# A change to a kernel

A Trainium2 kernel in Tile. Each change is traced through the code before it is run; then its result is given, and at the end why.

## The inputs

From the reference program:

~~~python
kernel_name = 'mk_conv_preact_d4_conv_nhwc128_e787d1'
~~~

The reference program's inputs, by name, type and shape:

~~~text
x: float32 [2, 128, 128, 128]
L0_conv_Wq: float32 [128, 128]
L0_conv_bq: float32 [128]
L0_conv_Wk: float32 [128, 128]
L0_conv_bk: float32 [128]
L0_conv_Wv: float32 [128, 128]
L0_conv_bv: float32 [128]
L0_conv_Wp: float32 [128, 128]
L0_conv_bp: float32 [128]
L0_conv_bias_table: float32 [2209, 4]
L1_conv_w1: float32 [128, 128, 16, 2]
L1_conv_w2: float32 [128, 128, 16, 2]
L1_conv_ff_w0: float32 [128, 512]
L1_conv_ff_b0: float32 [512]
L1_conv_ff_w1: float32 [512, 128]
L1_conv_ff_b1: float32 [128]
L1_conv_ln_g: float32 [128]
L1_conv_ln_b: float32 [128]
L2_conv_Wf: float32 [128, 128]
L2_conv_bf: float32 [128]
L2_conv_Wi: float32 [128, 128]
L2_conv_bi: float32 [128]
L2_conv_Wd: float32 [128, 128]
L2_conv_bd: float32 [128]
L2_conv_A_real: float32 [64, 7, 7]
L2_conv_A_imag: float32 [64, 7, 7]
L2_conv_B_real: float32 [64, 7, 7]
L2_conv_B_imag: float32 [64, 7, 7]
L3_conv_W_in: float32 [512, 128]
L3_conv_conv_w: float32 [256, 1, 3, 3]
L3_conv_conv_b: float32 [256]
L3_conv_x_proj_w: float32 [4, 40, 256]
L3_conv_dt_proj_w: float32 [4, 256, 8]
L3_conv_dt_proj_b: float32 [4, 256]
L3_conv_A_logs: float32 [1024, 16]
L3_conv_Ds: float32 [1024]
L3_conv_ln_w: float32 [256]
L3_conv_ln_b: float32 [256]
L3_conv_W_out: float32 [128, 256]
~~~

## The kernel

This version passes the check below. Parts that the changes do not touch are left out, as marked.

~~~python
import math
from contextlib import ExitStack, contextmanager
import numpy as np
import concourse.bass as bass
import concourse.tile as tile
from concourse import mybir
F32 = mybir.dt.float32
AF = mybir.ActivationFunctionType
ALU = mybir.AluOpType
PSUM = bass.MemoryType.PSUM
DRAM = bass.MemoryType.DRAM
P = 128
NB = 2
C = 128
HW = 128
# ... lines 16 to 20 left out
class Consts:
    def __init__(self, ctx, tc, ins):
        nc = tc.nc
        pool = ctx.enter_context(tc.tile_pool(name="consts", bufs=1))
        self.ident = pool.tile([P, P], F32, name="ident")
        nc.sync.dma_start(self.ident, ins["c_ident"])
# ... lines 27 to 32 left out
def rsqrt_of(nc, out, in_, eps, mhalf):
    nc.gpsimd.tensor_scalar(out, in_, eps, None, ALU.add)
    nc.gpsimd.tensor_tensor(out, out, mhalf, ALU.pow)
def group_affine(tc, cs, small, psum, stats, scale, shift, tag, ps_tag="gn_ps"):
# ... lines 37 to 44 left out
    nc.vector.tensor_tensor(dev, mv[:, 0:1], mean, ALU.subtract)
    var = small.tile([P, 1], F32, name=f"gn_var_{tag}", tag="gn_var")
    nc.vector.scalar_tensor_tensor(var, dev, dev, mv[:, 1:2], ALU.mult, ALU.add)
# ... lines 48 to 52 left out
    nc.vector.tensor_scalar(shift, mean, scale, -1.0, ALU.mult, ALU.mult)
def halves_affine(tc, cs, small, psum, stats, scale, shift, tag):
# ... lines 55 to 59 left out
    nc.vector.tensor_tensor(low, cs.group[:, 0:half], cs.group[:, half:P], ALU.add)
    nc.vector.tensor_scalar(low, low, 0.5, None, ALU.mult)
# ... lines 62 to 65 left out
    def grouped(a, name):
        ps = psum.tile([P, 512], F32, name=f"hn_{name}_ps_{tag}", tag=f"hn_{name}_ps")
        nc.tensor.matmul(ps[:, 0:2], mat, a, start=True, stop=True)
        out = small.tile([P, 2], F32, name=f"hn_{name}_{tag}", tag=f"hn_{name}")
        nc.vector.tensor_copy(out, ps[:, 0:2])
# ... lines 71 to 78 left out
    nc.vector.tensor_tensor(dev, mv[:, :, 0], mean, ALU.subtract)
    nc.vector.tensor_tensor(dev, dev, dev, ALU.mult)
    nc.vector.tensor_tensor(dev, dev, mv[:, :, 1], ALU.add)
# ... lines 82 to 84 left out
    nc.vector.tensor_scalar(shift, mean, scale, -1.0, ALU.mult, ALU.mult)
# ... lines 86 to 104 left out
def layer0(tc, cs, ins, x, x1, stats1):
# ... lines 106 to 111 left out
    with ExitStack() as ctx:
# ... lines 113 to 115 left out
        two = pool("l0_two", 2)
        three = pool("l0_three", 3)
        ps_s = pool("l0_ps_s", 1, space=PSUM)
        ps_t = pool("l0_ps_t", 2, space=PSUM)
        ps_o = pool("l0_ps_o", 1, space=PSUM)
        ps_m = pool("l0_ps_m", 1, space=PSUM)
        wt = {}
        for k in ("q", "k", "v", "p"):
            wt[k] = w.tile([P, P], F32, name=f"w{k}T")
            nc.sync.dma_start(wt[k], ins[f"w{k}T"])
# ... lines 126 to 132 left out
        for h in range(NH):
            for r in range(4):
                for a in range(2):
# ... lines 136 to 140 left out
                    p0 = 96 - 32 * r
                    nc.scalar.dma_start(bias[p0 : p0 + 32, h, a], src)
# ... lines 143 to 146 left out
        rowps = ps_m.tile([P, 512], F32, name="rowps", tag="misc")
        nc.tensor.matmul(rowps[:, 0:P], bvx, wt["p"], start=True, stop=True)
        rowb = w.tile([P, P], F32, name="rowb")
        nc.vector.tensor_tensor(rowb, rowps[:, 0:P], bprow, ALU.add)
        def turned(a):
            return a.rearrange("p (a q) -> p a q", q=P)[:, :, ::-1]
# ... lines 153 to 160 left out
        def stats_group(b, blk, g, ps, tag):
            xl = stats[b, blk]
            tps = ps.tile([P, 4, P], F32, name=f"xt_{b}_{blk}_{g}", tag=tag)
            for j in range(4):
                nc.tensor.transpose(tps[:, j, :], xl[:, 4 * g + j, :], cs.ident)
            nc.vector.bn_stats(stats[b][:, blk * 2 + g, :], tps.rearrange("p a b -> p (a b)"))
        def normalise(b):
            sc = one.tile([P, 1], F32, name=f"sc0_{b}", tag=f"sc0_{b}")
            sh = one.tile([P, 1], F32, name=f"sh0_{b}", tag=f"sh0_{b}")
            group_affine(tc, cs, two, ps_m, stats[b], sc, sh, f"l0_{b}", "misc")
# ... lines 171 to 181 left out
        def strip_group(b, k, half, g, ps, tag):
            xl, flip = xs_[b, k, half]
            sc, sh = affine[b]
            tps = ps.tile([P, 4, P], F32, name=f"xq_{b}_{k}_{half}_{g}", tag=tag)
            for j in range(4):
                r = 4 * g + j
                nc.tensor.transpose(tps[:, j, :], xl[:, 7 - r if flip else r, :], cs.ident)
            r = 8 * half + 4 * g
            for n in range(2):
                src = tps.rearrange("p r (c n w) -> p c r n w", n=2, w=HS)[:, :, :, n]
                dst = xs_[b, k][:, n : n + NW, r : r + 4, HS * (1 - n) : HS * (2 - n)]
                nc.vector.tensor_scalar(dst, src, sc, sh, ALU.mult, ALU.add)
# ... lines 194 to 199 left out
        def keys(b, k, j):
# ... lines 201 to 203 left out
            kps = ps_m.tile([P, 512], F32, name=f"kps_{b}_{k}_{j}", tag="misc")
# ... lines 205 to 208 left out
            nc.vector.tensor_scalar(
                kc[b, k].rearrange("p a r c -> p (a r c)")[:, cols], kps[:, 0:384],
                bcol["k"], None, ALU.add,
            )
        def strip_now(b, k):
            for half in range(2):
                strip_load(b, k, half)
                for g in range(2):
                    strip_group(b, k, half, g, ps_t, "tps")
# ... lines 218 to 220 left out
        def values(b, k, j):
# ... lines 222 to 225 left out
            vps = ps_m.tile([P, 512], F32, name=f"vps_{b}_{k}_{j}", tag="misc")
# ... lines 227 to 231 left out
            (nc.scalar.copy if j % 2 else nc.vector.tensor_copy)(
# ... lines 233 to 235 left out
        held = {}
        def residual(m):
            b, wh, ww = wins[m]
            r0, c0 = wh * WS, ww * WS
            v = held.setdefault(m, {})
# ... lines 241 to 245 left out
            nc.gpsimd.tensor_tensor(
                xres, xres, rowb.unsqueeze(1).to_broadcast([P, 2, C]), ALU.add
            )
            v["xres"] = xres
        def queries(m):
            b, wh, ww = wins[m]
            v = held.setdefault(m, {})
            qps = ps_m.tile([P, 512], F32, name=f"qps_{m}", tag="misc")
# ... lines 254 to 264 left out
            nc.vector.tensor_scalar(
                turned(qT), qps[:, 0:256].rearrange("p (a q) -> p a q", q=P),
                bcol["q"], qscale, ALU.add, ALU.mult,
            )
            v["qT"] = qT
        def scores(u, g):
# ... lines 271 to 274 left out
            for h in range(NH):
# ... lines 276 to 281 left out
                v["sps", qt, g].append(sps)
        def biased(u, g, h):
# ... lines 284 to 292 left out
            nc.vector.tensor_tensor_reduce(
                blocks(v["s", qt][:, h, 512 * g : 512 * g + 512]), blocks(v["sps", qt, g][h]),
                bias[:, h, :, r0 : r0 + WS, :].rearrange("p a r c -> p a (r c)"),
                op0=ALU.add, op1=ALU.min, scale=-1.0, scalar=3.0e38,
# ... lines 297 to 308 left out
        def turn(u, c):
            m, qt = divmod(u, 2)
            h, g = divmod(c, 2)
            v = held[m]
            if c == 0:
                v["pT", qt] = two.tile([P, NH, 8, P], F32, name=f"pT_{u}", tag="pT")
            tps = ps_t.tile([P, 4, P], F32, name=f"tps_{u}_{c}", tag="tps")
            for j in range(4):
                k0 = (4 * g + j) * P
                nc.tensor.transpose(tps[:, j, :], v["s", qt][:, h, k0 : k0 + P], cs.ident)
            dst = v["pT", qt][:, h, 4 * g : 4 * g + 4, :]
            if g == 0 and h < 3:
                nc.vector.tensor_copy(dst, tps)
            else:
                nc.scalar.copy(dst, tps)
# ... lines 324 to 349 left out
        def spread(m):
            v = held[m]
            rps = ps_m.tile([P, 512], F32, name=f"rps_{m}", tag="misc")
            for qt in range(2):
                nc.tensor.transpose(
                    rps[:, qt * P : (qt + 1) * P], v["recx"][:, qt, :], cs.ident
                )
            rT = two.tile([P, 256], F32, name=f"rT_{m}", tag="rT")
            nc.scalar.copy(rT, rps[:, 0:256])
            v["rT"] = rT
        def weighted(m):
            v = held[m]
            aT = two.tile([P, 256], F32, name=f"aT_{m}", tag="aT")
            nc.vector.tensor_tensor(
                turned(aT), v["ops"].rearrange("p (a q) -> p a q", q=P),
                v["rT"].rearrange("p (a q) -> p a q", q=P), ALU.mult,
            )
            v["aT"] = aT
        def project(m):
# ... lines 369 to 371 left out
            pps = ps_m.tile([P, 512], F32, name=f"pps_{m}", tag="misc")
# ... lines 373 to 378 left out
            nc.vector.tensor_tensor(
                xo, pps[:, 0:256].rearrange("p (a c) -> p a c", c=C), v["xres"], ALU.add
# ... lines 381 to 386 left out
        def measure(m):
            b, wh, ww = wins[m]
            v = held.pop(m)
            xps = ps_m.tile([P, 512], F32, name=f"xps_{m}", tag="misc")
            for qt in range(2):
                nc.tensor.transpose(xps[:, qt * P : (qt + 1) * P], v["xo"][:, qt, :], cs.ident)
            nc.vector.bn_stats(stats1[b][:, wh * NW + ww, :], xps[:, 0:256])
        def background(u):
# ... lines 395 to 398 left out
            if k <= NW:
                if t in (0, 2):
                    strip_load(b, k, t // 2)
                if 1 <= t <= 4:
                    strip_group(b, k, (t - 1) // 2, (t - 1) % 2, ps_m, "misc")
# ... lines 404 to 407 left out
            if b + 1 < NB:
                if k <= NW:
# ... lines 410 to 413 left out
                    if 12 <= t:
                        j = t - 12
                        stats_group(b + 1, 2 * wh + j // 2, j % 2, ps_m, "misc")
                else:
# ... lines 418 to 421 left out
                    if 1 <= t <= 4:
                        stats_group(b + 1, 14 + (t - 1) // 2, (t - 1) % 2, ps_m, "misc")
# ... lines 424 to 427 left out
                    if 7 <= t <= 10:
                        strip_group(b + 1, 0, (t - 7) // 2, (t - 7) % 2, ps_m, "misc")
# ... lines 430 to 440 left out
        slots = 2 * len(wins)
        with in_order(tc):
            for blk in range(16):
                stats_load(0, blk)
                for g in range(2):
                    stats_group(0, blk, g, ps_t, "tps")
# ... lines 447 to 454 left out
            for u in range(-1, slots + 3):
                m, qt = divmod(u, 2)
                live = 0 <= u < slots
                ahead = 0 <= u + 1 < slots
# ... lines 459 to 475 left out
                for i in range(4):
                    if ahead:
                        biased(u + 1, 0, i)
                    if live:
                        turn(u, i)
# ... lines 481 to 484 left out
                if live:
                    turn(u, 4)
                if ahead:
                    scores(u + 1, 1)
                for i in range(4):
                    if ahead:
                        biased(u + 1, 1, i)
                    if live and i < 3:
                        turn(u, 5 + i)
# ... lines 494 to 498 left out
                if second:
                    spread(m)
# ... lines 501 to 511 left out
def layer1(tc, cs, ins, x1, x2, stats1, stats2):
    nc = tc.nc
    NM, NCOMP, HID = 16, 32, 512
    with ExitStack() as ctx:
# ... lines 516 to 524 left out
        for d in range(2):
            t = w.tile([P, 4096], F32, name=f"wsp{d}")
            nc.scalar.dma_start(t, ins[f"L1_conv_w{d + 1}"].rearrange("i o k r -> i (o k r)"))
            wsp.append(t.rearrange("i (o k r) -> i o k r", k=NM, r=2))
# ... lines 529 to 540 left out
        with tc.tile_pool(name="l1_gn_ps", bufs=1, space=PSUM) as gps:
# ... lines 542 to 544 left out
        nc.vector.tensor_scalar(sh0, sh, math.sqrt(HW), None, ALU.mult)
        for b in range(NB):
            gts = []
            with tc.tile_pool(name=f"l1_x_{b}", bufs=3) as xpool, \
                 tc.tile_pool(name=f"l1_f_{b}", bufs=2) as fpool, \
                 tc.tile_pool(name=f"l1_psa_{b}", bufs=2, space=PSUM) as psa:
                for d in range(2):
                    f = fpool.tile([P, 48, HW], F32, name=f"f_{b}_{d}", tag="f")
                    for blk in range(8):
                        n0 = blk * 16
                        xl = xpool.tile([P, 16, C], F32, name=f"xd_{b}_{d}_{blk}", tag="xd")
# ... lines 556 to 570 left out
                    nc.vector.tensor_scalar(f[:, 0, :], f[:, 0, :], sh0[:, b : b + 1], None, ALU.add)
# ... lines 572 to 584 left out
                    for g in range(8):
                        tps = psa.tile([P, 4, P], F32, name=f"gtp_{b}_{d}_{g}", tag="gtps")
                        for j in range(4):
                            n0 = 4 * (4 * g + j)
                            nc.tensor.transpose(
                                tps[:, j, :], gm[:, n0 : n0 + 4, :].rearrange("o n k -> o (n k)"), cs.ident
                            )
                        if g % 2:
                            nc.vector.tensor_copy(gt[:, 4 * g : 4 * g + 4, :], tps)
                        else:
                            nc.scalar.copy(gt[:, 4 * g : 4 * g + 4, :], tps)
                    gts.append(gt)
            with tc.tile_pool(name=f"l1_acc_{b}", bufs=1) as accp, \
                 tc.tile_pool(name=f"l1_m_{b}", bufs=2) as mp, \
                 tc.tile_pool(name=f"l1_psb_{b}", bufs=2, space=PSUM) as psb, \
                 tc.tile_pool(name=f"l1_psc_{b}", bufs=1, space=PSUM) as psc:
                acc = accp.tile([P, HW, HW], F32, name=f"acc_{b}")
                for d in (1, 0):
                    for g in range(32):
# ... lines 604 to 607 left out
                        if d == 1:
                            nc.scalar.copy(
                                acc[:, :, 4 * g : 4 * g + 4].rearrange("o h w -> o w h"), ips
                            )
                        else:
                            part = acc[:, 4 * g : 4 * g + 4, :]
                            nc.vector.tensor_tensor(part, part, ips, ALU.add)
                for tb in range(32):
# ... lines 616 to 633 left out
                    nc.vector.tensor_tensor(h2, ops, wide(rows["ff_b1"]), ALU.add)
# ... lines 635 to 641 left out
                    for r in range(4):
                        nc.vector.tensor_scalar(
                            h2[:, r, :], h2[:, r, :], mv[:, r, 0:1], rstd[:, r : r + 1],
                            ALU.subtract, ALU.mult,
                        )
                    nc.gpsimd.tensor_tensor(xr, xr, wide(rows["ln_b"]), ALU.add)
                    nc.vector.tensor_tensor(h2, h2, wide(rows["ln_g"]), ALU.mult)
                    xo = mp.tile([P, 4, C], F32, name=f"xo1_{t}", tag="xo1")
                    nc.vector.tensor_tensor(xo, h2, xr, ALU.add)
                    xps = psc.tile([P, 4, P], F32, name=f"xps1_{t}", tag="xps1")
                    for r in range(4):
                        nc.tensor.transpose(xps[:, r, :], xo[:, r, :], cs.ident)
# ... lines 654 to 656 left out
                    nc.scalar.copy(xT, xps)
                    nc.sync.dma_start(x2[b, :, 512 * tb : 512 * tb + 512], xT)
def layer2(tc, cs, ins, x2, x3, stats2, stats3):
    nc = tc.nc
    HC = C // 2
    N = 512
    STEPS = HW * HW // (2 * N)
    with ExitStack() as ctx:
# ... lines 665 to 667 left out
        two = pool("l2_two", 2)
# ... lines 669 to 671 left out
        for j, k in enumerate("fid"):
            nc.scalar.dma_start(wcat[:, j, :], ins[f"L2_conv_W{k}"])
            h = ins[f"L2_conv_b{k}"]
            for p0 in (0, HC):
                nc.scalar.dma_start(
                    bcol[p0 : p0 + HC, j, :], bass.AP(h.tensor, h.offset, [[1, HC], [HC, 2]])
# ... lines 678 to 683 left out
        nc.vector.tensor_scalar(minus, cs.ident, -1.0, None, ALU.mult)
        ker = w.tile([P, 2, 2, HC], F32, name="ker")
        nc.gpsimd.memset(ker, 0.0)
        for j, k in enumerate("AB"):
# ... lines 688 to 693 left out
            nc.vector.tensor_scalar(ker[64:113, j, 1, :], ker[64:113, j, 1, :], -1.0, None, ALU.mult)
# ... lines 695 to 697 left out
        with tc.tile_pool(name="l2_gn_ps", bufs=1, space=PSUM) as gps:
            for b in range(NB):
# ... lines 700 to 703 left out
                for r in range(2):
                    cols = slice(r * HC, (r + 1) * HC)
                    for p0 in (0, HC):
                        nc.tensor.matmul(
                            aps[p0 : p0 + HC, r, :], cs.ident[:, cols], st, start=True, stop=True
                        )
                        for j in range(3):
                            nc.tensor.matmul(
                                bps[p0 : p0 + HC, j, r : r + 1], wcat[:, j, cols], st[:, 1:2],
# ... lines 713 to 715 left out
                nc.vector.tensor_tensor(bias[:, b], bcol, bps, ALU.add)
                nc.vector.tensor_scalar(bias[:, b, 0], bias[:, b, 0], 2.0, None, ALU.add)
                nc.vector.tensor_scalar(wg[:, b], wcat, st[:, 0:1], None, ALU.mult)
        ps_g = pool("l2_ps_g", 2, space=PSUM)
        ps_a = pool("l2_ps_a", 1, space=PSUM)
        ps_s = pool("l2_ps_s", 1, space=PSUM)
        halves = ((0, 0), (HC, 1))
        held = {}
# ... lines 724 to 730 left out
        def tile_of(i, name, shape, pl=one, tag=None):
            held.setdefault(i, {})[name] = t = pl.tile(shape, F32, name=f"{name}_{i}", tag=tag or f"l2{name}")
            return t
        D, W, H = [P, 2, NB, N], [P, NB, N], [P, N]
        def load(i):
            xT = tile_of(i, "xT", [P, NB, 2 * N], two)
            p0 = 2 * N * i
            for b in range(NB):
                nc.sync.dma_start(xT[:, b, :], x2[b, :, p0 : p0 + 2 * N])
            tab = tile_of(i, "tab", [P, 2 * N])
            nc.sync.dma_start(tab, ins["c_fft"][:, p0 : p0 + 2 * N])
        def load_halves(i):
            xh = tile_of(i, "xh", D, three)
            for q, h in halves:
                p0 = 2 * N * i + N * h
                for r in range(2):
                    nc.sync.dma_start(
                        xh[q : q + HC, r],
                        x2[:, r * HC : (r + 1) * HC, p0 : p0 + N].rearrange("b c n -> c b n"),
                    )
        def store(i):
            xh = held[i]["xh"]
            for q, h in halves:
                p0 = 2 * N * i + N * h
                for r in range(2):
                    nc.sync.dma_start(
                        x3[:, r * HC : (r + 1) * HC, p0 : p0 + N].rearrange("b c n -> c b n"),
                        xh[q : q + HC, r],
                    )
        def kernels(i, j, name):
            ps = tile_of(i, name, [P, 2, N], ps_a, "l2aps")
            for r in range(2):
                for q, h in halves:
                    nc.tensor.matmul(
                        ps[q : q + HC, r, :], ker[:, j, r, :], held[i]["tab"][:, h * N : (h + 1) * N],
                        start=True, stop=True,
                    )
            return ps
        def gate(i, j, r):
            ps = tile_of(i, f"g{j}{r}", W, ps_g, "l2gps")
            for b in range(NB):
                for q, h in halves:
                    nc.tensor.matmul(
                        ps[q : q + HC, b, :], wg[:, b, j, r * HC : (r + 1) * HC],
# ... lines 775 to 779 left out
        def front(i):
            h = lambda n: held[i][n]
            def a1():
                ps = kernels(i, 0, "aps")
                A.activation(tile_of(i, "sq", [P, 2, N]), ps, AF.Square)
            def a2():
                V.tensor_tensor(tile_of(i, "mag", H), h("sq")[:, 0], h("sq")[:, 1], ALU.add)
            def a3():
                A.activation(h("mag"), h("mag"), AF.Sqrt, bias=eps_col)
            def a4():
                V.tensor_scalar(tile_of(i, "rec", H), h("mag"), 1e-8, None, ALU.add)
# ... lines 791 to 794 left out
            def a7():
                V.scalar_tensor_tensor(h("rec"), h("mag"), 0.95, h("rec"), ALU.mult, ALU.mult)
            def a8():
                V.tensor_tensor(tile_of(i, "ar", [P, 2, N], two), h("aps"), over(h("rec"), 2), ALU.mult)
            def a9():
                A.activation(tile_of(i, "sq", [P, 2, N]), h("ar"), AF.Square)
            def a10():
                V.tensor_tensor(tile_of(i, "al", H, two), h("sq")[:, 0], h("sq")[:, 1], ALU.add)
                kernels(i, 1, "bps")
            def a11():
                A.copy(tile_of(i, "br", [P, 2, N]), h("bps"))
# ... lines 806 to 813 left out
            def d1(r):
                if r == 0:
                    tile_of(i, "e", D)
                gated(i, 2, r, h("e"), AF.Abs)
# ... lines 818 to 825 left out
            def d4(r):
                if r == 0:
                    tile_of(i, "up", D)
                A.activation(h("up")[:, r], h("e")[:, r], AF.Identity, bias=one_col)
            def d5(r):
                if r == 0:
                    tile_of(i, "ln", D)
                A.activation(h("ln")[:, r], h("up")[:, r], AF.Ln)
            def c5():
                V.scalar_tensor_tensor(h("e"), h("up"), -1.0, h("e"), ALU.add, ALU.subtract)
            def d6(r):
                ps = tile_of(i, f"sp{r}", W, ps_s, "l2sps")
                for b in range(NB):
                    nc.tensor.matmul(ps[:, b], cs.ident, h("s")[:, r, b], start=True, stop=False)
                    nc.tensor.matmul(ps[:, b], cs.ident, h("ln")[:, r, b], start=False, stop=False)
                    nc.tensor.matmul(ps[:, b], minus, h("e")[:, r, b], start=False, stop=True)
            def d7(r):
                V.scalar_tensor_tensor(h("ig")[:, r], h(f"sp{r}"), 0.1, h("ig")[:, r], ALU.mult, ALU.mult)
# ... lines 844 to 851 left out
            def v1():
                V.tensor_tensor(tile_of(i, "v", D, two), h("xn"), both(h("br")[:, 0]), ALU.mult)
            def v2():
                V.tensor_tensor(h("xn"), h("xn"), both(h("br")[:, 1]), ALU.mult)
            def v3():
                V.tensor_tensor(h("v")[:, 0], h("v")[:, 0], h("xn")[:, 1], ALU.subtract)
            def v4():
                V.tensor_tensor(h("v")[:, 1], h("v")[:, 1], h("xn")[:, 0], ALU.add)
            def v5():
                V.tensor_tensor(h("v"), h("v"), h("ig"), ALU.mult)
# ... lines 862 to 869 left out
        def back(i):
# ... lines 871 to 878 left out
            M, AD, SU = ALU.mult, ALU.add, ALU.subtract
            def last(r):
                ps = tile_of(i, f"xs{r}", W, ps_s, "l2sps")
                for n in range(NB):
                    nc.tensor.matmul(ps[:, n], cs.ident, v["xh"][:, r, n], start=True, stop=False)
                    nc.tensor.matmul(ps[:, n], cs.ident, v["hv"][:, r, n], start=False, stop=False)
                    nc.tensor.matmul(ps[:, n], cs.ident, v["m1"][:, r, n], start=False, stop=True)
                A.copy(v["xh"][:, r], ps)
            def measure(r):
                for n in range(NB):
                    V.bn_stats(stats3[n][:, r * STEPS + i, :], v[f"xs{r}"][:, n])
                if r == 1:
                    store(i)
# ... lines 892 to 951 left out
def layer3_conv(tc, cs, ins, x3, xs, xst, sc, sh):
# ... lines 953 to 955 left out
    with ExitStack() as ctx:
        pool = lambda name, bufs, **kw: ctx.enter_context(tc.tile_pool(name=name, bufs=bufs, **kw))
        w = pool("l3a_w", 1)
        two = pool("l3a_two", 2)
        three = pool("l3a_three", 3)
        ps_t = pool("l3a_ps_t", 2, space=PSUM)
        ps_z = pool("l3a_ps_z", 2, space=PSUM)
        ps_c = pool("l3a_ps_c", 2, space=PSUM)
# ... lines 964 to 971 left out
        nc.vector.tensor_tensor(
            cw, cw, win.unsqueeze(1).to_broadcast([P, most, 256]), ALU.mult
        )
        for b in range(NB):
            for hg in range(4):
# ... lines 977 to 985 left out
                while r < end:
# ... lines 987 to 991 left out
                    p0 = r - 32 * hg + 1
                    nc.scalar.activation(
                        xpad[:, p0 : p0 + n, 1:129], xl[:, 0:n, :], AF.Identity,
# ... lines 995 to 998 left out
                for e in range(2):
# ... lines 1000 to 1004 left out
                    for r in range(0, 34, 4):
# ... lines 1006 to 1011 left out
                        nc.scalar.copy(xz[:, r : r + n, 1:129], zps[:, 0:n, :])
                    xwe = three.tile([P, 4, 32, 32], F32, name=f"xw_{t}", tag="xw")
                    xw.append(xwe)
                    for g in range(4):
# ... lines 1016 to 1026 left out
                        for tap in range(MATS[e], TAPS):
                            dy, dx = tap // 3, tap % 3
                            r = 8 * g + dy
                            nc.vector.scalar_tensor_tensor(
                                acc, xz[:, r : r + 8, dx : dx + HW], cv[:, tap, e : e + 1],
                                cps if tap == MATS[e] else acc, ALU.mult, ALU.add,
                            )
                        nc.scalar.activation(
                            xwe[:, :, 8 * g : 8 * g + 8, :].rearrange("p g r w -> p r g w"),
                            acc.rearrange("p r (g w) -> p r g w", w=32),
                            AF.Silu, bias=cb[:, e : e + 1],
                        )
                for wg in range(4):
                    t = f"{b}_{hg}_{wg}"
                    xv = two.tile([P, 2, 32, 32], F32, name=f"xv_{t}", tag="xv")
                    for e in range(2):
                        nc.scalar.copy(xv[:, e], xw[e][:, wg].rearrange("p h w -> p w h"))
                        nc.sync.dma_start(
                            xs[0, b, hg, wg, :, e, :], xw[e][:, wg].rearrange("p h w -> p (h w)")
                        )
                        nc.sync.dma_start(
                            xs[1, b, hg, wg, :, e, :], xv[:, e].rearrange("p w h -> p (w h)")
                        )
                    xt = two.tile([P, 8, 256], F32, name=f"xt_{t}", tag="xt")
                    for g in range(4):
                        tps = ps_t.tile([P, 2, 2, P], F32, name=f"xtps_{t}_{g}", tag="x3t")
                        for j in range(2):
                            for e in range(2):
                                h0 = 4 * (2 * g + j)
                                nc.tensor.transpose(
                                    tps[:, j, e, :],
                                    xw[e][:, wg, h0 : h0 + 4, :].rearrange("p h w -> p (h w)"),
                                    cs.ident,
                                )
                        nc.scalar.copy(
                            xt[:, 2 * g : 2 * g + 2, :], tps.rearrange("p j e d -> p j (e d)")
                        )
                    nc.sync.dma_start(xst[b, hg, wg].rearrange("(t p) d -> p t d", p=P), xt)
def layer3_scan(tc, cs, ins, xs, xst, yc, ys):
    nc = tc.nc
    NS, DR, NX, T = 16, 8, 40, 512
    with ExitStack() as ctx:
        pool = lambda name, bufs, **kw: ctx.enter_context(tc.tile_pool(name=name, bufs=bufs, **kw))
        w = pool("l3b_w", 1)
        one = pool("l3b_one", 1)
        two = pool("l3b_two", 2)
        three = pool("l3b_three", 3)
        four = pool("l3b_four", 4)
# ... lines 1075 to 1081 stand in the diff
        )
        sel = w.tile([P, 32], F32, name="sel")
        nc.sync.dma_start(sel, ins["c_sel32"])
        xpw = w.tile([P, 4, 2, NX], F32, name="xpw")
        for k in range(4):
            nc.sync.dma_start(xpw[:, k], ins["x_projT"][k].rearrange("(e p) c -> p e c", p=P))
        dtw = w.tile([65, 4, 256], F32, name="dtw")
        nc.sync.dma_start(dtw, ins["dt_ext"])
        xds = []
        for i in range(2):
            t = w.tile([65, T], F32, name=f"xd{i}")
            nc.gpsimd.memset(t, 0.0)
            nc.gpsimd.memset(t[64:65, :], 1.0)
            xds.append(t)
        dsk = w.tile([P, 2, 2, 2], F32, name="dsk")
        nc.sync.dma_start(dsk.rearrange("p a b c -> p (a b c)"), cols_of(ins["L3_conv_Ds"], 1024))
        nc.vector.tensor_tensor(dsk[:, 0], dsk[:, 0], dsk[:, 1], ALU.add)
        na = w.tile([P, 4, 32], F32, name="na")
        nc.sync.dma_start(na, ins["A_logs_t"])
        nc.scalar.activation(na, na, AF.Exp)
        nc.vector.tensor_scalar(na, na, -1.0, None, ALU.mult)
        parts = [
            (b, order + 2 * back, s, sub)
            for b in range(NB)
            for order in range(2)
            for back in range(2)
            for s in (range(15, -1, -1) if back else range(16))
            for sub in ((1, 0) if back else (0, 1))
        ]
        zero = w.tile([P, NB, 4, 32], F32, name="states")
        nc.gpsimd.memset(zero, 0.0)
        states = {(b, k): zero[:, b, k] for b in range(NB) for k in range(4)}
        held = {}
        def tag_of(i):
            return "_".join(map(str, parts[i]))
        def place(i):
            b, k, s, sub = parts[i]
            return b, (s % 4, s // 4) if k % 2 else (s // 4, s % 4)
        def load_x(i):
            b, k, s, sub = parts[i]
            _, (hg, wg) = place(i)
            xc = four.tile([P, 2, T], F32, name=f"xc_{tag_of(i)}", tag="xc")
            nc.sync.dma_start(xc, xs[k % 2, b, hg, wg, :, :, sub * T : sub * T + T])
            held[i] = {"xc": xc}
        def load_u(i):
            b, k, s, sub = parts[i]
            _, (hg, wg) = place(i)
            ut = one.tile([P, 4, 256], F32, name=f"ut_{tag_of(i)}", tag="ut")
            px = xst[b, hg, wg]
            if k % 2:
                cols = px.rearrange("(h t w) d -> w h t d", h=32, w=4)
                for w4 in range(4):
                    nc.sync.dma_start(
                        ut[32 * w4 : 32 * w4 + 32], cols[w4, :, 4 * sub : 4 * sub + 4, :]
                    )
            else:
                nc.sync.dma_start(
                    ut, px.rearrange("(t p) d -> p t d", p=P)[:, 4 * sub : 4 * sub + 4, :]
                )
            held[i]["ut"] = ut
        def project(e):
            def f(i):
                k = parts[i][1]
                v = held[i]
                if e == 0:
                    v["xps"] = ps_m.tile([P, T], F32, name=f"xdps_{tag_of(i)}", tag="misc")
                nc.tensor.matmul(
                    v["xps"][0:NX, :], xpw[:, k, e, :], v["xc"][:, e, :],
                    start=(e == 0), stop=(e == 1),
                )
            return f
        def projected(i):
            v = held[i]
            xd = xds[i % 2]
            nc.scalar.copy(xd[0:NX, :], v["xps"][0:NX, :])
            v["cd"] = dr.tile([NS, T], F32, name=f"cd_{tag_of(i)}", tag="cd")
            nc.sync.dma_start(v["cd"], xd[DR + NS : NX, :])
            v["xd"] = xd
        def turn_b(i):
            v = held[i]
            v["bps"] = ps_m.tile([P, 4, NX], F32, name=f"btps_{tag_of(i)}", tag="misc")
            for j in range(4):
                nc.tensor.transpose(
                    v["bps"][:, j, :], v["xd"][0:NX, j * P : (j + 1) * P], cs.ident[0:NX, 0:NX]
                )
        def turned_b(i):
# ... lines 1168 to 1188 stand in the diff
            v = held[i]
            up = one.tile([P, 2, T], F32, name=f"up_{tag_of(i)}", tag="up")
            nc.vector.tensor_scalar(up, v["ae"], 1.0, None, ALU.add)
            v["up"] = up
        def softplus_c(i):
            v = held[i]
# ... lines 1195 to 1220 stand in the diff
            dd = dr.tile([2, P, T], F32, name=f"dd_{t}", tag="dd")
            nc.sync.dma_start(dd.rearrange("e p t -> p e t"), v["dl"])
            db = two.tile([P, 8, T], F32, name=f"db_{t}", tag="db")
            for n in range(4):
                src = bass.AP(dd.tensor, dd.offset, [[T, 32], [32 * T, 8], [1, T]])
                nc.sync.dma_start(db[32 * n : 32 * n + 32], src)
            cb = two.tile([P, 4, T], F32, name=f"cb_{t}", tag="cb")
            cd = v["cd"]
            for n in range(4):
                src = bass.AP(cd.tensor, cd.offset + n * T, [[0, 32], [4 * T, 4], [1, T]])
                nc.sync.dma_start(cb[32 * n : 32 * n + 32], src)
            v["db"], v["cb"] = db, cb
# ... lines 1233 to 1255 stand in the diff
                yf = one.tile([P, 2, T], F32, name=f"yf_{tag_of(i)}", tag="yf")
                nc.sync.dma_start(yf, yc[b, k - 2, s, sub])
                held[i]["yf"] = yf
        def skip(e):
            def f(i):
                k = parts[i][1]
                v = held[i]
                if e == 0:
                    v["ysb"] = one.tile([P, 2, T], F32, name=f"ysb_{tag_of(i)}", tag="ysb")
                ysb, yps = v["ysb"], v["yps"]
                if k < 2:
                    nc.vector.scalar_tensor_tensor(
                        ysb[:, e, :], v["xc"][:, e, :], dsk[:, 0, k, e : e + 1], yps[e],
                        ALU.mult, ALU.add,
                    )
                else:
                    nc.vector.tensor_tensor(ysb[:, e, :], v["yf"][:, e, :], yps[e], ALU.add)
            return f
        def pixels_of(i):
            b, k, s, sub = parts[i]
            i0 = 8 * s + 4 * sub
            if k % 2 == 0:
                return ys[b, 0].rearrange("(i j) d -> j i d", j=P)[:, i0 : i0 + 4, :]
            return ys[b, 1].rearrange("(j i) d -> j i d", i=P)[:, i0 : i0 + 4, :]
        def unturn(g):
            def f(i):
                b, k, s, sub = parts[i]
                if k < 2:
                    if g == 0:
# ... lines 1285 to 1319 stand in the diff
                i, rest = divmod(g - r, 8)
                if where == place and rest == 0 and 0 <= i < len(parts):
                    step(i)
        def exponentials(g):
            i, s = divmod(g, 8)
            q, e = divmod(s, 2)
            k = parts[i][1]
            da = three.tile([P, 4, T], F32, name=f"da_{tag_of(i)}_{s}", tag="da")
            for j in range(4):
                c = 8 * q + 4 * e + j
                nc.scalar.activation(
                    da[:, j, :], held[i]["db"][:, 4 * e + j, :], AF.Exp, scale=na[:, k, c : c + 1]
                )
            held[i][("da", s)] = da
        def products(g):
            i, s = divmod(g, 8)
            q, half = divmod(s, 2)
            v = held[i]
            but = five.tile([P, 2, 8, 4, 32], F32, name=f"but_{tag_of(i)}_{s}", tag="but")
            v[("but", q, half)] = but
            bt = v["bt"]
            du = v["du"].rearrange("p t (g c) -> p t g c", c=32)
            for j in range(2):
                tb = 2 * half + j
                for n in range(4):
                    c = DR + 4 * q + n
                    if n == 3 and (tb < 3 or q % 2):
                        nc.gpsimd.tensor_tensor(
                            but[:, j, :, n, :], du[:, tb],
                            bt[:, tb, c : c + 1].unsqueeze(2).to_broadcast([P, 8, 32]), ALU.mult,
                        )
                    else:
                        nc.scalar.activation(
                            but[:, j, :, n, :], du[:, tb], AF.Copy, scale=bt[:, tb, c : c + 1]
                        )
        def sums(g):
            i, s = divmod(g, 8)
            q, e = divmod(s, 2)
            v = held[i]
            if q == 0:
                v.setdefault("yps", {})[e] = ps_y.tile(
                    [P, T], F32, name=f"yps_{tag_of(i)}_{e}", tag=f"yps{e}"
# ... lines 1362 to 1366 left out
                    start=(q == 0), stop=(q == 3),
                )
        def tiles(g):
            i, s = divmod(g, 8)
            q, e = divmod(s, 2)
            b, k, _, _ = parts[i]
            rev = k >= 2
            v = held[i]
            state = states[(b, k)]
            da = v.pop(("da", s))
            hs = three.tile([P, 4, T], F32, name=f"hs_{tag_of(i)}_{s}", tag="hs")
            c0 = 8 * q + 4 * e
            for j in range(4):
                ups = ps_u.tile([P, T], F32, name=f"ups_{tag_of(i)}_{s}_{j}", tag="ups")
                for tb in range(4):
                    nc.tensor.transpose(
                        ups[:, tb * P : (tb + 1) * P],
                        v[("but", q, tb // 2)][:, tb % 2, 4 * e + j].rearrange("p n c -> p (n c)"),
                        cs.ident,
                    )
                o, a, u = hs[:, j, :], da[:, j, :], ups
                if rev:
                    o, a, u = o[:, ::-1], a[:, ::-1], u[:, ::-1]
                nc.vector.tensor_tensor_scan(
                    o, a, u, state[:, c0 + j : c0 + j + 1], ALU.mult, ALU.add
                )
                at(g, j)
            v[("hs", s)] = hs
        def kept(g):
            i, s = divmod(g, 8)
            b, k, _, _ = parts[i]
            hs = held[i][("hs", s)]
            last = hs[:, :, 0:1] if k >= 2 else hs[:, :, T - 1 : T]
            nc.scalar.copy(states[(b, k)][:, 4 * s : 4 * s + 4].unsqueeze(2), last)
        def weighted(g):
            i, s = divmod(g, 8)
            v = held[i]
            hs = v[("hs", s)]
            nc.gpsimd.tensor_tensor(
                hs, hs, v["cb"][:, s // 2, :].unsqueeze(1).to_broadcast([P, 4, T]), ALU.mult
            )
        slots = 8 * len(parts)
        with in_order(tc):
            for g in range(-15, slots + 7):
                at(g, "head")
                if 0 <= g + 1 < slots:
                    exponentials(g + 1)
                if 0 <= g - 1 < slots:
                    kept(g - 1)
                at(g, "mid")
                if 0 <= g + 2 < slots:
                    products(g + 2)
                if 0 <= g - 1 < slots:
                    weighted(g - 1)
                if 0 <= g < slots:
                    tiles(g)
                else:
                    for j in range(4):
                        at(g, j)
                if 0 <= g - 2 < slots:
                    sums(g - 2)
                at(g, "end")
def layer3_out(tc, cs, ins, x3, ys, out, sc, sh):
    nc = tc.nc
    D = 256
    T = 4 * HW
    with ExitStack() as ctx:
        pool = lambda name, bufs, **kw: ctx.enter_context(tc.tile_pool(name=name, bufs=bufs, **kw))
        w = pool("l3c_w", 1)
        two = pool("l3c_two", 2)
        four = pool("l3c_four", 6)
        ps = pool("l3c_ps", 2, space=PSUM)
        wz = w.tile([P, D], F32, name="wz")
        nc.sync.dma_start(wz, ins["winT"][:, 256:512])
        wo = w.tile([P, 2, C], F32, name="wo")
        nc.sync.dma_start(wo, ins["woutT"].rearrange("(e p) c -> p e c", p=P))
        lnw = w.tile([P, 2], F32, name="lnw")
        nc.sync.dma_start(lnw, cols_of(ins["L3_conv_ln_w"], D))
        lnb = w.tile([P, 2], F32, name="lnb")
        nc.sync.dma_start(lnb, cols_of(ins["L3_conv_ln_b"], D))
        held = {}
        def load(m):
            b, it = divmod(m, 32)
            xl = four.tile([P, T], F32, name=f"xl3_{m}", tag="xl3")
            nc.sync.dma_start(xl, x3[b, :, T * it : T * it + T])
            ys2 = []
            for k in range(2):
# ... lines 1454 to 1457 left out
                ys2.append(y)
            held[m] = {"xl": xl, "y": ys2[0], "y2": ys2[1]}
        def join(m):
            v = held[m]
            nc.vector.tensor_tensor(v["y"], v["y"], v["y2"], ALU.add)
        def normal(m):
            v = held[m]
            b = m // 32
            v["xT"] = two.tile([P, T], F32, name=f"xT3_{m}", tag="xT3")
# ... lines 1467 to 1469 left out
        def gate(m):
            v = held[m]
            z = two.tile([P, 2, T], F32, name=f"z_{m}", tag="z")
            for e in range(2):
                zps = ps.tile([P, T], F32, name=f"zps_{m}_{e}", tag="zps")
# ... lines 1475 to 1479 left out
        def norm(m):
# ... lines 1481 to 1489 left out
            for r in range(4):
                nc.vector.tensor_scalar(
                    y[:, r, :], y[:, r, :], mv[:, r, 0:1], rstd[:, r : r + 1],
                    ALU.subtract, ALU.mult,
                )
        def weigh(m):
            v = held[m]
            yT = two.tile([P, 2, T], F32, name=f"yT_{m}", tag="yT")
            for e in range(2):
                yps = ps.tile([P, 4, P], F32, name=f"yTp_{m}_{e}", tag="yTp")
                for r in range(4):
                    nc.tensor.transpose(
                        yps[:, r, :], v["y"][:, r, e * P : (e + 1) * P], cs.ident
# ... lines 1503 to 1507 left out
            nc.vector.tensor_tensor(yT, yT, v["z"], ALU.mult)
            v["yT"] = yT
        def project(m):
            v = held.pop(m)
            b, it = divmod(m, 32)
            ops = ps.tile([P, 4, C], F32, name=f"ops3_{m}", tag="ops3")
            for r in range(4):
                px = slice(r * P, (r + 1) * P)
                nc.tensor.matmul(ops[:, r, :], v["xl"][:, px], cs.ident, start=True, stop=False)
# ... lines 1517 to 1521 left out
            nc.scalar.copy(xo, ops)
# ... lines 1523 to 1529 left out
def program(tc, ins, out):
    nc = tc.nc
    with ExitStack() as ctx:
        dram = ctx.enter_context(tc.tile_pool(name="scratch", bufs=1, space=DRAM))
        cs = Consts(ctx, tc, ins)
# ... lines 1535 to 1550 left out
        with tc.tile_pool(name="l3_gn", bufs=2) as small, \
             tc.tile_pool(name="l3_gn_ps", bufs=1, space=PSUM) as gps:
# ... lines 1553 to 1557 left out
def constants():
# ... lines 1559 to 1564 left out
    two = np.where(k == 0, 1.0, 2.0)
    idft = np.concatenate([(co * two).T, (-si * np.where(k == 0, 0.0, 2.0)).T], axis=0)
# ... lines 1567 to 1590 left out
def laid_out(inputs):
    a = {n: np.asarray(inputs[n]) for n in _RAW}
    g = lambda n: np.asarray(inputs[n])
    for k in "qkvp":
        a[f"w{k}T"] = g(f"L0_conv_W{k}").T
    tab = g("L0_conv_bias_table")
    a["table_rev"] = np.concatenate([tab[-8:], tab[:1841]], axis=0)[::-1].T
    for k in "AB":
        for r in ("real", "imag"):
            a[f"ker_{k}_{r}"] = g(f"L2_conv_{k}_{r}").reshape(64, 49).T
    a["winT"] = g("L3_conv_W_in").T
    a["conv_w_t"] = g("L3_conv_conv_w").reshape(256, 9).T
# ... lines 1603 to 1609 left out
    a["woutT"] = g("L3_conv_W_out").T
# ... lines 1611 to 1627 left out
~~~

## The check

Each version is built for the chip and then run in the instruction-level simulator with its race detector on. The run must end, and the outputs must be finite and agree with the reference within bounds. A version can fail by a data race, a semaphore race, a deadlock, NaN or inf, wrong values, a read of memory that it has not written, or a refusal by the build. The simulator fills memory that was never written with NaN and refuses most reads of bytes that still belong to an earlier tile. Tile gives a tile its slot at its first write; tiles of one tag take their slots in the order in which the code first writes them, while other ready work may be reordered; a deadlock over slots is found when the kernel is built.

## Change 1, to the kernel above

~~~diff
--- before.py
+++ after.py
@@ -1075,7 +1075,7 @@
         five = pool("l3b_five", 5)
         ps_u = pool("l3b_ps_u", 3, space=PSUM)
         ps_y = pool("l3b_ps_y", 1, space=PSUM)
-        ps_m = pool("l3b_ps_m", 3, space=PSUM)
+        ps_m = pool("l3b_ps_m", 1, space=PSUM)
         dr = pool("l3b_dr", 3, space=DRAM)
         tc.keep_in_program_order(
             nc.scalar.preload_act_table_set("natural_log_exp_and_others")
@@ -1168,21 +1168,22 @@
             v = held[i]
             v["bt"] = two.tile([P, 4, NX], F32, name=f"bt_{tag_of(i)}", tag="bt")
             nc.vector.tensor_copy(v["bt"], v["bps"])
+        def two_banks(i, name):
+            return ps_m.tile([P, 2, T], F32, name=f"{name}_{tag_of(i)}", tag="pair")
         def ranks(e):
             def f(i):
                 k = parts[i][1]
                 v = held[i]
-                ps = ps_m.tile([P, T], F32, name=f"dtps_{tag_of(i)}_{e}", tag="misc")
+                if e == 0:
+                    v["dps"] = two_banks(i, "dtps")
                 nc.tensor.matmul(
-                    ps, dtw[:, k, e * P : (e + 1) * P], v["xd"], start=True, stop=True
-                )
-                v.setdefault("dps", []).append(ps)
+                    v["dps"][:, e], dtw[:, k, e * P : (e + 1) * P], v["xd"], start=True, stop=True
+                )
             return f
         def softplus_a(i):
             v = held[i]
             ae = one.tile([P, 2, T], F32, name=f"ae_{tag_of(i)}", tag="ae")
-            for e in range(2):
-                nc.scalar.activation(ae[:, e, :], v["dps"][e], AF.Abs)
+            nc.scalar.activation(ae, v["dps"], AF.Abs)
             nc.scalar.activation(ae, ae, AF.Exp, scale=-1.0)
             v["ae"] = ae
         def softplus_b(i):
@@ -1195,26 +1196,17 @@
             dl = one.tile([P, 2, T], F32, name=f"dl_{tag_of(i)}", tag="dl")
             nc.scalar.activation(dl, v["up"], AF.Ln)
             v["dl"] = dl
-        def softplus_d(e):
-            def f(i):
-                v = held[i]
-                ps = v["dps"][e]
-                nc.vector.scalar_tensor_tensor(ps, ps, 0.0, v["ae"][:, e, :], ALU.max, ALU.add)
-            return f
-        def softplus_e(e):
-            def f(i):
-                v = held[i]
-                ps = v["dps"][e]
-                nc.vector.scalar_tensor_tensor(
-                    ps, v["up"][:, e, :], -1.0, ps, ALU.add, ALU.subtract
-                )
-            return f
-        def softplus_f(e):
-            def f(i):
-                v = held[i]
-                dl = v["dl"][:, e, :]
-                nc.vector.tensor_tensor(dl, dl, v["dps"][e], ALU.subtract)
-            return f
+        def softplus_d(i):
+            v = held[i]
+            ps = v["dps"]
+            nc.vector.scalar_tensor_tensor(ps, ps, 0.0, v["ae"], ALU.max, ALU.add)
+        def softplus_e(i):
+            v = held[i]
+            ps = v["dps"]
+            nc.vector.scalar_tensor_tensor(ps, v["up"], -1.0, ps, ALU.add, ALU.subtract)
+        def softplus_f(i):
+            v = held[i]
+            nc.vector.tensor_tensor(v["dl"], v["dl"], v["dps"], ALU.subtract)
         def spread(i):
             v = held[i]
             t = tag_of(i)
@@ -1233,23 +1225,21 @@
         def turn(g):
             def f(i):
                 v = held[i]
-                tps = ps_m.tile([P, 2, 2, P], F32, name=f"dltps_{tag_of(i)}_{g}", tag="misc")
+                if g == 0:
+                    v["tps"] = two_banks(i, "dltps")
                 for j in range(2):
                     for e in range(2):
                         p0 = (2 * g + j) * P
-                        nc.tensor.transpose(tps[:, j, e, :], v["dl"][:, e, p0 : p0 + P], cs.ident)
-                v.setdefault("tps", []).append(tps)
+                        nc.tensor.transpose(
+                            v["tps"][:, g, 256 * j + P * e : 256 * j + P * e + P],
+                            v["dl"][:, e, p0 : p0 + P], cs.ident,
+                        )
             return f
-        def turned(g):
-            def f(i):
-                v = held[i]
-                if g == 0:
-                    v["du"] = two.tile([P, 4, 256], F32, name=f"du_{tag_of(i)}", tag="du")
-                nc.vector.tensor_tensor(
-                    v["du"][:, 2 * g : 2 * g + 2, :], v["ut"][:, 2 * g : 2 * g + 2, :],
-                    v["tps"][g].rearrange("p j e d -> p j (e d)"), ALU.mult,
-                )
-            return f
+        def turned(i):
+            v = held[i]
+            v["du"] = two.tile([P, 4, 256], F32, name=f"du_{tag_of(i)}", tag="du")
+            flat = lambda a: a.rearrange("p t d -> p (t d)")
+            nc.vector.tensor_tensor(flat(v["du"]), flat(v["ut"]), flat(v["tps"]), ALU.mult)
         def load_forth(i):
             b, k, s, sub = parts[i]
             if k >= 2:
@@ -1285,35 +1275,35 @@
                         nc.sync.dma_start(yc[b, k, s, sub], held.pop(i)["ysb"])
                     return
                 v = held[i]
-                tps = ps_m.tile([P, 2, 2, P], F32, name=f"ytps_{tag_of(i)}_{g}", tag="misc")
+                if g == 0:
+                    v["ytps"] = two_banks(i, "ytps")
                 for j in range(2):
                     for e in range(2):
                         p0 = (2 * g + j) * P
-                        nc.tensor.transpose(tps[:, j, e, :], v["ysb"][:, e, p0 : p0 + P], cs.ident)
-                v.setdefault("ytps", []).append(tps)
+                        nc.tensor.transpose(
+                            v["ytps"][:, g, 256 * j + P * e : 256 * j + P * e + P],
+                            v["ysb"][:, e, p0 : p0 + P], cs.ident,
+                        )
             return f
         def store(i):
             if parts[i][1] < 2:
                 return
             v = held.pop(i)
             yt = one.tile([P, 4, 256], F32, name=f"yt_{tag_of(i)}", tag="yt")
-            for g in range(2):
-                nc.scalar.copy(
-                    yt[:, 2 * g : 2 * g + 2, :], v["ytps"][g].rearrange("p j e d -> p j (e d)")
-                )
+            flat = lambda a: a.rearrange("p t d -> p (t d)")
+            nc.scalar.copy(flat(yt), flat(v["ytps"]))
             nc.sync.dma_start(pixels_of(i), yt)
         steps = [
             (-15, "end", load_x), (-10, "end", load_u),
             (-10, 1, project(0)), (-10, 2, project(1)), (-9, "head", projected),
             (-8, 0, turn_b), (-8, 1, ranks(0)), (-8, 2, ranks(1)),
             (-7, "head", softplus_a), (-7, 0, turned_b), (-7, 2, softplus_b),
-            (-6, "mid", softplus_c), (-6, 0, softplus_d(0)), (-6, 1, softplus_d(1)),
-            (-6, 2, softplus_e(0)), (-6, 3, softplus_e(1)),
-            (-5, 0, softplus_f(0)), (-5, 1, softplus_f(1)), (-5, 2, spread),
-            (-4, 0, turn(0)), (-4, 1, turn(1)), (-3, 0, turned(0)), (-3, 1, turned(1)),
+            (-6, "mid", softplus_c), (-6, 0, softplus_d), (-6, 2, softplus_e),
+            (-5, 0, softplus_f), (-5, 2, spread),
+            (-4, 0, turn(0)), (-4, 1, turn(1)), (-3, 0, turned),
             (6, "end", load_forth), (9, 3, skip(0)), (10, 3, skip(1)),
-            (13, 2, unturn(0)), (13, 3, unturn(1)),
-            (14, "head", store),
+            (14, 0, unturn(0)), (14, 1, unturn(1)),
+            (15, "head", store),
         ]
         def at(g, place):
             for r, where, step in steps:
~~~

### Trace

1. Hunks in diff order.
   - `ps_m` goes from `bufs` 3 to 1.
   - `two_banks` adds tag "pair", shape [128, 2, 512] F32, in `ps_m`; `ranks(e)` writes one bank each of a "pair" tile `dtps`.
   - `softplus_a` reads both banks in one activation.
   - `softplus_d`, `softplus_e` and `softplus_f` lose their per-`e` forms and work over 1024 columns.
   - `turn(g)` writes bank g of a "pair" tile `dltps`; `turned` becomes one multiply into `du`.
   - `unturn(g)` writes bank g of a "pair" tile `ytps`; `store` becomes one copy into `yt`.
   - `steps`: `unturn` moves from (13, 2)/(13, 3) to (14, 0)/(14, 1), `store` from (14, "head") to (15, "head"), and the merged steps take one entry each.

2. PSUM space. `ps_u` takes 3 banks. `ps_y` takes tags `yps0` and `yps1`, 2 banks. `ps_m` takes "misc" at 2 KiB (1 bank) and "pair" at 2*512*4 = 4096 bytes (2 banks). The sum is 3+2+3 = 8 banks, exactly the 8 the Trainium skill's PSUM page gives per partition. Nothing in SBUF grows: `dl`, `du`, `yt` and `ae` keep their shapes. Space closes.

3. Is the single "misc" slot held by two tiles at once? `at` runs a step when `g - r` equals 8*i. For part i, `xdps` is written at 8i-10 places 1 and 2, and read by `projected` at 8i-9 "head". `btps` is written at 8i-8 place 0 and read by `turned_b` at 8i-7 place 0. Modulo 8 the spans are 6 to 7 and 0 to 1. For part 1 the next `xdps` is at g = -2, after `turned_b(0)` at -7. No overlap.

4. Is the single "pair" slot held by two tiles at once? `dtps` lives from 8i-8 place 1 to `softplus_f` at 8i-5 place 0: residues 0 to 3. `dltps` lives from 8i-4 place 0 to `turned` at 8i-3 place 0: residues 4 to 5. `ytps` lives from 8i+14 place 0 to `store` at 8i+15 "head": residues 6 to 7. A middle trip, i = 100: `ytps(100)` opens at 814 and is read at 815 "head"; `dltps(102)` runs 812 to 813; `dtps(103)` opens at 816 place 1. Each writer comes after the previous tile's last reader in the code, so a slot wait points backwards and no cycle forms.

5. Operands. Each matmul or transpose stays in one bank: `v["dps"][:, e]` is 512 fp32, and `256 * j + P * e` reaches 256+128+128 = 512 at most. The ScalarE and VectorE instructions span two banks, which the skill's advanced details page allows for reads on trn2; writes of the kind in `softplus_d` are fp32. Each VectorE instruction has one PSUM input: `ps` beside `v["ae"]`, `v["up"]` beside `ps`, `v["dl"]` beside `v["dps"]`, `ut` beside `tps`. All are legal on the counts that the PSUM page names.

6. Index agreement. Block 2g+j, half e lands at 512g + 256j + 128e = 256(2g+j) + 128e. Flattened `ut`, `du` and `yt` of [P, 4, 256] use the same number. For g=1, j=1, e=1 it is 896 on both sides. The value order is preserved.

7. Softplus: `ps` becomes max(ps,0)+ae, then (up-1)-ps, then dl - ps. Same arithmetic as before, with `dl` made at "mid" of 8i-6 and used by `spread` at 8i-5 place 2, after `softplus_f`. Closes.

8. Forward results. For k < 2, `unturn(0)` stores `yc` and pops `held`, now at 8i+14 place 0. The nearest reader is part 32 (k = 2, s = 15, sub = 1), which needs what part 31 wrote. The write is at 8*31+14 = 262 place 0; `load_forth(32)` is at 8*32+6 = 262 "end". The write is still earlier in the code, so the read has a writer to depend on. `ysb(31)` is also released before `skip(0)` of part 32 at 265 place 3. Closes.

9. Does every part still reach its last step? `len(parts)` = 2*2*2*16*2 = 256, so `slots` = 2048. The loop is `for g in range(-15, slots + 7)`, last g = 2054. First trip: `load_x(0)` at g = -15, present. Part 0 is k = 0; the first part that stores is i = 32, at 8*32+15 = 271, present. Last part, i = 255: `unturn` at 2040+14 = 2054, places 0 and 1, reached through the `else` branch. `store(255)` needs g = 2040+15 = 2055, which the loop does not visit. With the old offset 14 it fell on 2054 "head", the last trip exactly. The loop bound lies outside the diff and is unchanged.

10. What `store(255)` would have written: part 255 is (b=1, k=3, s=0, sub=0). `pixels_of` gives i0 = 0 and `ys[1, 1]` seen as "(j i) d -> j i d" at `[:, 0:4, :]`: 128*4*256 fp32 values. Does another part cover them? i0 = 8*s + 4*sub is 0 for s = 0, sub = 0 only, and k < 2 writes `yc`, not `ys`. No other store fills the region. The `zero` memset touches states in SBUF only.

11. Who reads it: `layer3_out` loads two tiles per m from `ys` for k in 0, 1 (the exact slices are left out), and `join` adds them for every pixel, with m going over b and `it` up to 31. Pixels j*128+i with i in 0..3 of batch 1 are needed by the output. `ys` is DRAM scratch of this kernel, so those bytes have never been written and hold the NaN fill. The read is met on every schedule, and nothing in the build counts the missing trip.

12. Weighing. The bank merge looks sound in capacity, lifetimes, indices and operand rules. The certain fault is the lost final store: step 15 against a loop that ends at offset 14 for the last part. The first symptom to expect is `layer3_out` reading `ys` bytes never written; the same event could be reported as NaN, which is the second choice.

Verdict before the run: it reads memory that it has not written, or goes out of bounds (chance of passing: 4 in 100).

### Result

The version produced NaN or inf.

~~~text
NonfiniteError: ys_77 has 4096 nan elements, 3.125%
~~~

## Trying a fix

Step 9 found it: `store(255)` needs trip 2055. The message's 4096 NaNs in `ys_77` are 16 pixels times 256 values, 3.125% of a 512-pixel read (131072 values): four rows `j`, each with `i` 0 to 3, the pixels of step 10.

~~~diff
--- before.py
+++ after.py
@@ -1398,5 +1398,5 @@
         slots = 8 * len(parts)
         with in_order(tc):
-            for g in range(-15, slots + 7):
+            for g in range(-15, slots + 8):
                 at(g, "head")
                 if 0 <= g + 1 < slots:
~~~

The last trip becomes 2055, whose "head" runs `store(255)` after `unturn` at 2054. Every other step of that trip is shut out by its own guard or by `i < len(parts)`, so the trip adds no index past 255 and no tile but the last `yt`. Banks stay at 8. What remains is a second fault behind the NaN, for instance in the merged two-bank instructions; steps 3 to 8 of the trace make that unlikely. Chance of passing: 93 in 100.

The patched version passed the check.

The pass confirms that one added trip is enough for the check and that the check finds no second fault behind the NaN; it was not run on a chip. The patch cures the fault and gives up no part of the change. The forecast's "shut out by its own guard or by `i < len(parts)`" is false: for `skip` and `unturn`, i is 255 on that trip, and `rest == 0` bars them. The 512-pixel read is a guess at left-out slices that fits `T = 4 * HW`.

## Why change 1 failed

The rule comes from the code: `at(g, place)` runs a step only when `i, rest = divmod(g - r, 8)` gives `rest == 0`, so part i reaches offset r only if the loop visits 8i + r. Before the change, `(14, "head", store)` was the largest offset, and the loop's end fitted it exactly. A chip would be harmed too: the code omits the write, so the output takes whatever the DRAM scratch held. The chip case is not run.

The trace in hindsight. Step 9 decided it; steps 10 and 11 carried the hole to the reader. Step 12 did not hold where it says "The first symptom to expect is `layer3_out` reading `ys` bytes never written". The check reported NaN, the symptom that the step ranked second. Step 11 rested on the left-out slices of the `ys` loads; the message's count and percentage fit a read of 512 pixels, but the slices themselves are not printed. The patched version keeps the merged banks and passes, so the check accepts the 8-bank sum, the lifetimes and the flattened indices of steps 2 to 8.

To carry over. When a step's offset in a software-pipelined schedule is moved later, compute the trip that the last item now needs and compare it with the last value of the unchanged loop bound.
